# A change to a kernel

A Trainium2 kernel in raw Bass. Each change is traced through the code before it is run; then its result is given, and at the end why.

## The inputs

From the reference program:

~~~python
kernel_name = 'mk_adj_resnorm_d2_adj_r2_b9aadf'
_drawn_inputs = setup_inputs
def setup_inputs(seed: int=0):
    np.random.seed(seed)
    _w = jnp.asarray
    def _rec_inputs():
        import jax
        import jax.numpy as jnp
        _gk = jax.random.key(seed)
        x = 7.22e-05 + 1 * jax.random.normal(jax.random.fold_in(_gk, 1), (16, 512, 256), jnp.float32)
        _a = jax.random.bernoulli(jax.random.fold_in(_gk, 2), 0.00390625, (16, 512, 512))
        _a = jnp.logical_or(_a, jnp.swapaxes(_a, -1, -2))
        _a = jnp.logical_or(_a, jnp.eye(512, dtype=bool))
        _af = _a.astype(jnp.float32)
        _af = _af * jax.random.uniform(jax.random.fold_in(_gk, 3), (16, 512, 512), jnp.float32, 0.05, 1)
        adj = _af
        return (x, adj)
    x, adj = _rec_inputs()
    def _L0_gnn_setup():
        import jax, jax.numpy as jnp
        import numpy as np
        key = jax.random.key(seed)
        k1, k2, k3 = jax.random.split(key, 3)
        B, N, F, D = (8, 1024, 256, 256)
        x = jax.random.normal(k1, (B, N, F), dtype=jnp.float32)
        a = jax.random.uniform(k2, (B, N, N), dtype=jnp.float32)
        kernel = jax.random.normal(k3, (F, D), dtype=jnp.float32) * (1.0 / np.sqrt(F))
        return {'x': x, 'a': a, 'kernel': kernel}
    _L0_gnn_all = _L0_gnn_setup()
    _L0_gnn_in = {k: v for k, v in _L0_gnn_all.items() if k in ('kernel',)}
    del _L0_gnn_all
    def _L1_gnn_setup():
        import jax, jax.numpy as jnp
        import numpy as np
        B, N, D = (8, 1024, 256)
        key = jax.random.key(seed)
        ks = jax.random.split(key, 8)
        scale = 0.5 / np.sqrt(D)
        x = jax.random.normal(ks[0], (B, N, D), dtype=jnp.float32)
        adj = jax.random.uniform(ks[1], (B, N, N), dtype=jnp.float32)
        Wq_w = jax.random.normal(ks[2], (D, D), dtype=jnp.float32) * scale
        Wk_w = jax.random.normal(ks[3], (D, D), dtype=jnp.float32) * scale
        Wv_w = jax.random.normal(ks[4], (D, D), dtype=jnp.float32) * scale
        Wq_b = jnp.zeros((D,), dtype=jnp.float32)
        Wk_b = jnp.zeros((D,), dtype=jnp.float32)
        Wv_b = jnp.zeros((D,), dtype=jnp.float32)
        return {'x': x, 'adj': adj, 'Wq_w': Wq_w, 'Wq_b': Wq_b, 'Wk_w': Wk_w, 'Wk_b': Wk_b, 'Wv_w': Wv_w, 'Wv_b': Wv_b}
    _L1_gnn_all = _L1_gnn_setup()
    _L1_gnn_in = {k: v for k, v in _L1_gnn_all.items() if k in ('Wq_w', 'Wq_b', 'Wk_w', 'Wk_b', 'Wv_w', 'Wv_b')}
    del _L1_gnn_all
    return {'x': x, 'adj': adj, 'L0_gnn_kernel': _L0_gnn_in['kernel'], 'L1_gnn_Wq_w': _L1_gnn_in['Wq_w'], 'L1_gnn_Wq_b': _L1_gnn_in['Wq_b'], 'L1_gnn_Wk_w': _L1_gnn_in['Wk_w'], 'L1_gnn_Wk_b': _L1_gnn_in['Wk_b'], 'L1_gnn_Wv_w': _L1_gnn_in['Wv_w'], 'L1_gnn_Wv_b': _L1_gnn_in['Wv_b']}
def setup_inputs(seed=0):
    import zlib
    import numpy as np
    out = dict(_drawn_inputs(seed))
    spreads = {'L1_gnn_Wq_b': (0.0, 0.1), 'L1_gnn_Wk_b': (0.0, 0.1), 'L1_gnn_Wv_b': (0.0, 0.1)}
    factors = {}
    for name, (base, spread) in spreads.items():
        noise = np.random.default_rng([zlib.crc32(name.encode()), seed]).standard_normal(out[name].shape)
        drawn = base * np.exp(spread * noise) if base else spread * noise
        out[name] = jnp.asarray(drawn.astype(out[name].dtype))
    for name, factor in factors.items():
        out[name] = (out[name] * factor).astype(out[name].dtype)
    return out
~~~

## The kernel

This version passes the check below. Parts that the changes do not touch are left out, as marked.

~~~python
import concourse.bass as bass
from concourse import mybir
from contextlib import ExitStack
P = 128
GRAPHS = 16
NODES = 512
FEATURES = 256
BLOCKS = NODES // P
CHUNKS = FEATURES // P
HALF = NODES // 2
VCOLS = FEATURES + 2
BANK = 512
EPS = 1e-5
def build(nc, x, adj_t, w0, wq_bq, wk, wv_t, bq_rep, bk_col, bv_rep, identity, out):
    f32, f32r = mybir.dt.float32, mybir.dt.float32r
    ALU, ACT, AX = mybir.AluOpType, mybir.ActivationFunctionType, mybir.AxisListType
    with ExitStack() as ctx:
        def sbuf(name, shape, dtype=f32):
            return ctx.enter_context(nc.sbuf_tensor(name, shape, dtype))
        def sem(name):
            return ctx.enter_context(nc.semaphore(name))
        adj = sbuf("adj", [P, 2, BLOCKS, NODES])
        xin = sbuf("xin", [P, 2, BLOCKS, FEATURES])
        adj_h = sbuf("adj_h", [P, BLOCKS, NODES], f32r)
        adj_l = sbuf("adj_l", [P, BLOCKS, NODES], f32r)
        x_h = sbuf("x_h", [P, BLOCKS, FEATURES], f32r)
        x_l = sbuf("x_l", [P, BLOCKS, FEATURES], f32r)
        t_h = sbuf("t_h", [P, 2, CHUNKS, HALF], f32r)
        t_l = sbuf("t_l", [P, 2, CHUNKS, HALF], f32r)
        r = sbuf("r", [P, BLOCKS, FEATURES])
# ... lines 31 to 36 left out
        v_h = sbuf("v_h", [P, BLOCKS, VCOLS], f32r)
        v_l = sbuf("v_l", [P, BLOCKS, VCOLS], f32r)
# ... lines 39 to 41 left out
        wgt_h = sbuf("wgt_h", [P, BLOCKS, NODES], f32r)
        wgt_l = sbuf("wgt_l", [P, BLOCKS, NODES], f32r)
        u = sbuf("u", [P, BLOCKS, FEATURES])
        yout = sbuf("yout", [P, 2, BLOCKS, FEATURES])
# ... lines 46 to 58 left out
        rstd2 = sbuf("rstd2", [P, BLOCKS])
        shift2 = sbuf("shift2", [P, BLOCKS])
# ... lines 61 to 76 left out
        psum = ctx.enter_context(nc.psum_tensor("psum", [P, 8, BANK], f32))
        Y_BANK = [0, 1]
        V_BANK = 2
        S_BANK = [6, 7, 0, 1]
        T_BANK = [2, 3]
        O_BANK = [4, 5]
        X1T_BANK = [4, 5]
        Q_BANK = [6, 7, 3, 2]
        FOLD_BANK = [0, 1]
        BIAS_BANK = 6
        x_in = [sem("x_in0"), sem("x_in1")]
        adj_in = [sem("adj_in0"), sem("adj_in1")]
        adj0_in = [sem(f"adj0_in{k}") for k in range(BLOCKS)]
        stored = [sem("stored0"), sem("stored1")]
        last_stored = [sem("last_stored0"), sem("last_stored1")]
        w0_in, wk_in, wq_in, wv_in, bv_in, id_in = (
# ... lines 93 to 95 left out
        fold_mm, bias_mm, bias_out = sem("fold_mm"), sem("bias_mm"), sem("bias_out")
        wqkh_out, wqkl_out = sem("wqkh_out"), sem("wqkl_out")
        wvc_out, wvh_out, wvl_out = sem("wvc_out"), sem("wvh_out"), sem("wvl_out")
        xh_out, xl_out = sem("xh_out"), sem("xl_out")
        adjh_out, adjl_out = sem("adjh_out"), sem("adjl_out")
        t_mm, th_out, tl_out = sem("t_mm"), sem("th_out"), sem("tl_out")
        o_mm, r_out = sem("o_mm"), sem("r_out")
# ... lines 103 to 105 left out
        shift1_out, x1_out, x1_out_act = sem("shift1_out"), sem("x1_out"), sem("x1_out_act")
        x1b_out = sem("x1b_out")
        x1t_mm, x1th_out, x1tl_out = sem("x1t_mm"), sem("x1th_out"), sem("x1tl_out")
        y_mm, yh_out, yl_out = sem("y_mm"), sem("yh_out"), sem("yl_out")
        v_mm, vh_out, vl_out = sem("v_mm"), sem("vh_out"), sem("vl_out")
        c_out = sem("c_out")
        s_mm, exp_out = sem("s_mm"), sem("exp_out")
        wgt_out, wgth_out, wgtl_out = sem("wgt_out"), sem("wgth_out"), sem("wgtl_out")
        q_mm, rsum_out, u_out = sem("q_mm"), sem("rsum_out"), sem("u_out")
        mv2_out, var2_out, rstd2_out, shift2_out = sem("mv2_out"), sem("var2_out"), sem("rstd2_out"), sem("shift2_out")
        norm_out = sem("norm_out")
        def reach(engine, semaphore, i, m, each, nth):
            value = m * each + nth
            if isinstance(i, int):
                if i * each + value > 0:
                    engine.wait_ge(semaphore, i * each + value)
            else:
                engine.wait_ge(semaphore, i * each + value)
        def reach_dma(engine, by_parity, i, m, earlier=0):
            value = 16 * (m // 2 + 1 - earlier)
            if isinstance(i, int):
                if 8 * i + value > 0:
                    engine.wait_ge(by_parity[m % 2], 8 * i + value)
            else:
                engine.wait_ge(by_parity[m % 2], i * 8 + value)
        def exists(i, m):
            return not isinstance(i, int) or 0 <= i + m < GRAPHS
        def is_first(i, m):
            return isinstance(i, int) and i + m == 0
        def is_last(i, m):
            return isinstance(i, int) and i + m == GRAPHS - 1
        def each_turn(engine, turn):
            for b in range(-1, 2):
                turn(0, b)
            with engine.Fori(1, GRAPHS // 2 - 1) as pair:
                for m in range(2):
                    turn(pair * 2, m)
            for b in range(GRAPHS - 2, GRAPHS + 1):
                turn(0, b)
        def graph(dram, i, m):
            return dram[bass.ds(i + m, 1), :, :].rearrange("g p n -> (g p) n")
        def passes(high, low, moving_high, moving_low):
            return ((high, moving_high), (high, moving_low), (low, moving_high))
        def low_last(high, low, moving_high, moving_low):
            return ([(high, mv, c) for c in range(CHUNKS) for mv in (moving_high, moving_low)]
                    + [(low, moving_high, c) for c in range(CHUNKS)])
        block = ctx.enter_context(nc.Block())
        @block.sync
        def _(sp):
            def load_x(i, m):
                sp.dma_start(xin[:, m % 2].rearrange("p k f -> p (k f)"), graph(x, i, m)).then_inc(x_in[m % 2], 16)
            def store_pair(pair):
                cols = slice(2 * pair * FEATURES, 2 * (pair + 1) * FEATURES)
                sp.dma_start(out[GRAPHS - 1, :, cols],
                             yout[:, (GRAPHS - 1) % 2, 2 * pair:2 * pair + 2, :].rearrange("p k f -> p (k f)")
                             ).then_inc(last_stored[pair], 16)
            def load_adj(i, m):
                sp.dma_start(adj[:, m % 2].rearrange("p k n -> p (k n)"), graph(adj_t, i, m)).then_inc(adj_in[m % 2], 16)
            load_x(0, 0)
            for k in range(BLOCKS):
                sp.dma_start(adj[:, 0, k, :], adj_t[0, :, k * NODES:(k + 1) * NODES]).then_inc(adj0_in[k], 16)
            for tile, dram, loaded in ((w0_f, w0, w0_in), (wk_f, wk, wk_in), (wq_f, wq_bq, wq_in), (wv_f, wv_t, wv_in)):
                sp.dma_start(tile[:, :, :].rearrange("p k f -> p (k f)"), dram).then_inc(loaded, 16)
            sp.dma_start(ident[:, :], identity).then_inc(id_in, 16)
            sp.dma_start(bkc[:, :], bk_col).then_inc(bk_in, 16)
            sp.dma_start(bqr[:, :, :].rearrange("p k f -> p (k f)"), bq_rep).then_inc(bqr_in, 16)
            sp.dma_start(bv[:, :], bv_rep).then_inc(bv_in, 16)
            load_x(0, 1)
            load_adj(0, 1)
            def turn(i, m):
                if exists(i, m) and exists(i, m + 2):
                    reach(sp, r_out, i, m, 2, 2)
                    load_x(i, m + 2)
                if exists(i, m - 1):
                    if is_last(i, m - 1):
                        sp.wait_ge(norm_out, 2 * GRAPHS)
                        store_pair(1)
                    else:
                        reach(sp, norm_out, i, m - 1, 2, 2)
                        sp.dma_start(graph(out, i, m - 1), yout[:, (m - 1) % 2].rearrange("p k f -> p (k f)")
                                     ).then_inc(stored[(m - 1) % 2], 16)
                if exists(i, m) and exists(i, m + 2):
                    reach(sp, wgt_out, i, m, 4, 4)
                    load_adj(i, m + 2)
                if is_last(i, m):
                    sp.wait_ge(norm_out, 2 * GRAPHS - 1)
                    store_pair(0)
            each_turn(sp, turn)
            sp.wait_ge(stored[0], 16 * GRAPHS // 2)
            sp.wait_ge(stored[1], 16 * (GRAPHS // 2 - 1))
            for pair in range(2):
                sp.wait_ge(last_stored[pair], 16)
        @block.tensor
        def _(pe):
            def fold_weights():
                pe.wait_ge(wk_in, 16)
                pe.wait_ge(wq_in, 16)
                for c in range(CHUNKS):
                    for o in range(CHUNKS):
                        last = nc.tensor.matmul(psum[:, FOLD_BANK[c], 0:VCOLS], wk_f[:, o, c * P:(c + 1) * P],
                                                wq_f[:, o, :], start=(o == 0), stop=(o == CHUNKS - 1))
                last.then_inc(fold_mm, 1)
            def fold_biases():
                pe.wait_ge(bk_in, 16)
                pe.wait_ge(bqr_in, 16)
                for c in range(CHUNKS):
                    for o in range(CHUNKS):
                        nc.tensor.matmul(psum[:, BIAS_BANK, c:c + 1], wq_f[:, o, c * P:(c + 1) * P], bkc[:, o:o + 1],
                                         start=(o == 0), stop=(o == CHUNKS - 1))
                for o in range(CHUNKS):
                    last = nc.tensor.matmul(psum[:, BIAS_BANK, CHUNKS:CHUNKS + 1], bqr[:, o, :], bkc[:, o:o + 1],
                                            start=(o == 0), stop=(o == CHUNKS - 1))
                last.then_inc(bias_mm, 1)
# ... lines 219 to 230 left out
            def make_v(i, m):
                reach(pe, u_out, i, m - 1, 4, 4)
                for k in range(BLOCKS):
                    rows = slice(k * P, (k + 1) * P)
                    for n, (st, mv, c) in enumerate(low_last(x1t_h, x1t_l, wv_h, wv_l)):
                        last = nc.tensor.matmul(psum[:, V_BANK + k, 0:VCOLS], st[:, c, rows], mv[:, c, :],
                                                start=(n == 0), stop=(n == 3 * CHUNKS - 1))
                    if k % 2:
                        last.then_inc(v_mm, 1)
            def make_scores(i, m):
                reach(pe, yh_out, i, m, 2, 2)
                reach(pe, yl_out, i, m, 2, 2)
                for k in range(BLOCKS):
                    rows = slice(k * P, (k + 1) * P)
                    for n, (st, mv, c) in enumerate(low_last(y_h, y_l, x1t_h, x1t_l)):
                        last = nc.tensor.matmul(psum[:, S_BANK[k], :], st[:, c, rows], mv[:, c, :],
                                                start=(n == 0), stop=(n == 3 * CHUNKS - 1))
                    last.then_inc(s_mm, 1)
            def make_t(i, m):
                reach(pe, xh_out, i, m, 1, 1)
                reach(pe, xl_out, i, m, 1, 1)
                reach(pe, vl_out, i, m - 1, 2, 2)
                for half in range(2):
                    nodes = slice(half * HALF, (half + 1) * HALF)
                    for f in range(CHUNKS):
                        cols = slice(f * P, (f + 1) * P)
                        for k in range(BLOCKS):
                            if half == 0 and f == 0:
                                reach(pe, adjh_out, i, m, 4, k + 1)
                                reach(pe, adjl_out, i, m, 4, k + 1)
                            for n, (st, mv) in enumerate(passes(x_h, x_l, adj_h, adj_l)):
                                last = nc.tensor.matmul(psum[:, T_BANK[half], f * HALF:(f + 1) * HALF],
                                                        st[:, k, cols], mv[:, k, nodes],
                                                        start=(k == 0 and n == 0), stop=(k == BLOCKS - 1 and n == 2))
                    last.then_inc(t_mm, 1)
            def make_o(i, m):
                for half in range(2):
                    reach(pe, th_out, i, m, 2, half + 1)
                    for k in range(2):
                        rows = slice(k * P, (k + 1) * P)
                        for n, (st, mv, c) in enumerate(low_last(t_h, t_l, w0_h, w0_l)):
                            if k == 0 and n == 2 * CHUNKS:
                                reach(pe, tl_out, i, m, 2, half + 1)
                            last = nc.tensor.matmul(psum[:, O_BANK[half], k * FEATURES:(k + 1) * FEATURES],
                                                    st[:, half, c, rows], mv[:, c, :],
                                                    start=(n == 0), stop=(n == 3 * CHUNKS - 1))
                    last.then_inc(o_mm, 1)
            def make_attention(i, m, q):
                if q == 0:
                    reach(pe, vh_out, i, m, 2, 2)
                    reach(pe, vl_out, i, m, 2, 2)
                rows = slice(q * P, (q + 1) * P)
                for k in range(BLOCKS):
                    if q == 0:
                        reach(pe, wgth_out, i, m, 4, k + 1)
                        reach(pe, wgtl_out, i, m, 4, k + 1)
                    for n, (st, mv) in enumerate(passes(wgt_h, wgt_l, v_h, v_l)):
                        last = nc.tensor.matmul(psum[:, Q_BANK[q], 0:VCOLS], st[:, k, rows], mv[:, k, :],
                                                start=(k == 0 and n == 0), stop=(k == BLOCKS - 1 and n == 2))
                last.then_inc(q_mm, 1)
            def make_x1t(i, m):
                for k in range(BLOCKS):
                    if k % 2 == 0:
                        reach(pe, x1_out, i, m, 2, k // 2 + 1)
                    else:
                        reach(pe, x1_out_act, i, m, 2, k // 2 + 1)
                    for c in range(CHUNKS):
                        last = nc.tensor.transpose(psum[:, X1T_BANK[c], k * P:(k + 1) * P],
                                                   x1[:, k, c * P:(c + 1) * P], ident[:, :])
                last.then_inc(x1t_mm, 1)
            def turn(i, m):
                if exists(i, m):
                    if is_first(i, m):
                        pe.wait_ge(wqkh_out, 1)
                        pe.wait_ge(wqkl_out, 1)
                    make_y(i, m)
                    if is_first(i, m):
                        pe.wait_ge(wvh_out, 1)
                        pe.wait_ge(wvl_out, 1)
                    make_v(i, m)
                    make_scores(i, m)
                if exists(i, m + 1):
                    make_t(i, m + 1)
                    if is_first(i, m + 1):
                        pe.wait_ge(w0h_out, 1)
                        pe.wait_ge(w0l_out, 1)
                    make_o(i, m + 1)
                    if is_first(i, m + 1):
                        fold_weights()
                if exists(i, m):
                    for q in range(3):
                        make_attention(i, m, q)
                if exists(i, m + 1):
                    if is_first(i, m + 1):
                        pe.wait_ge(id_in, 16)
                    make_x1t(i, m + 1)
                    if is_first(i, m + 1):
                        fold_biases()
                if exists(i, m):
                    make_attention(i, m, 3)
            each_turn(pe, turn)
        @block.scalar
        def _(act):
            flat = lambda t: t[:, :, :].rearrange("p a b -> p (a b)")
            nc.scalar.preload_act_table(ACT.Exp)
            def split_x(i, m):
                reach_dma(act, x_in, i, m)
                nc.scalar.activation(flat(x_h), xin[:, m % 2].rearrange("p k f -> p (k f)"), ACT.Copy).then_inc(xh_out, 1)
            def split_adj(i, m, k):
                if is_first(i, m):
                    act.wait_ge(adj0_in[k], 16)
                elif k == 0:
                    reach_dma(act, adj_in, i, m, earlier=(m + 1) % 2)
                nc.scalar.activation(adj_h[:, k, :], adj[:, m % 2, k, :], ACT.Copy).then_inc(adjh_out, 1)
            split_x(0, 0)
            def normalise(i, m, pair):
                reach(act, shift2_out, i, m, 2, pair + 1)
                if pair == 0:
                    reach_dma(act, stored, i, m - 2)
                for k in (2 * pair, 2 * pair + 1):
                    last = nc.scalar.activation(yout[:, m % 2, k, :], u[:, k, :], ACT.Identity,
                                                bias=shift2[:, k:k + 1], scale=rstd2[:, k:k + 1])
                last.then_inc(norm_out, 1)
            def turn(i, m):
                now, after = exists(i, m), exists(i, m + 1)
                if after:
                    split_adj(i, m + 1, 0)
                    split_adj(i, m + 1, 1)
                for fo in range(CHUNKS):
                    if now:
                        if is_first(i, m) and fo == 0:
                            act.wait_ge(bias_out, 1)
                        reach(act, y_mm, i, m, 2, fo + 1)
                        nc.scalar.activation(y_h[:, fo, :], psum[:, Y_BANK[fo], :], ACT.Identity,
                                             bias=y_bias[:, fo:fo + 1]).then_inc(yh_out, 1)
                    if after:
                        split_adj(i, m + 1, 2 + fo)
                if is_first(i, m + 1):
                    act.wait_ge(w0_in, 16)
                    nc.scalar.activation(flat(w0_h), flat(w0_f), ACT.Copy).then_inc(w0h_out, 1)
                if now:
                    for pair in range(2):
                        reach(act, v_mm, i, m, 2, pair + 1)
                        nc.scalar.activation(v_h[:, 2 * pair:2 * pair + 2, 0:FEATURES],
                                             psum[:, V_BANK + 2 * pair:V_BANK + 2 * pair + 2, 0:FEATURES],
                                             ACT.Copy).then_inc(vh_out, 1)
                if exists(i, m - 1) and not is_last(i, m):
                    if not is_last(i, m - 1):
                        normalise(i, m - 1, 0)
                    normalise(i, m - 1, 1)
                def split_weights(k):
                    reach(act, wgt_out, i, m, 4, k + 1)
                    nc.scalar.activation(wgt_h[:, k, :], wgt[:, k, :], ACT.Copy).then_inc(wgth_out, 1)
# ... lines 384 to 392 left out
                if after:
                    for half in range(2):
                        reach(act, t_mm, i, m + 1, 2, half + 1)
                        nc.scalar.activation(t_h[:, half].rearrange("p c n -> p (c n)"), psum[:, T_BANK[half], :],
                                             ACT.Copy).then_inc(th_out, 1)
                if exists(i, m + 2) and exists(i, m + 1):
                    split_x(i, m + 2)
                if after:
                    for half in range(2):
                        k = 2 * half + 1
                        reach(act, shift1_out, i, m + 1, 2, half + 1)
                        nc.scalar.activation(x1[:, k, :], r[:, k, :], ACT.Identity, bias=shift1[:, k:k + 1],
                                             scale=mrstd1[:, k:k + 1]).then_inc(x1_out_act, 1)
                if is_first(i, m + 1):
                    act.wait_ge(fold_mm, 1)
                    nc.scalar.activation(wqk_h[:, :, :], psum[:, 0:2, 0:FEATURES], ACT.Copy).then_inc(wqkh_out, 1)
                    act.wait_ge(wvc_out, 1)
                    nc.scalar.activation(flat(wv_h), flat(wv_f), ACT.Copy).then_inc(wvh_out, 1)
                if after:
                    reach(act, x1t_mm, i, m + 1, 1, 1)
# ... lines 413 to 420 left out
        def _(dve):
# ... lines 422 to 425 left out
            nc.vector.memset(as32(v_h[:, :, FEATURES + 1:VCOLS]), 0.0)
            nc.vector.memset(as32(v_l[:, :, FEATURES:VCOLS]), 0.0)
            def find_mask(i, m):
                reach_dma(dve, x_in, i, m)
                nc.vector.tensor_reduce(xmax[:, :], xin[:, m % 2], AX.X, ALU.max,
                                        apply_absolute_value=True).then_inc(mask_max, 1)
                reach(dve, mask_max, i, m, 1, 1)
                nc.vector.tensor_scalar(mask[:, :], xmax[:, :], 0.0, None, ALU.is_gt).then_inc(mask_out, 1)
            def add_attention(i, m, queries):
                for q in queries:
                    reach(dve, q_mm, i, m, 4, q + 1)
                    nc.vector.reciprocal(rsum[:, q:q + 1], psum[:, Q_BANK[q], FEATURES:FEATURES + 1]).then_inc(rsum_out, 1)
                if queries[0] == 0:
                    reach(dve, x1b_out, i, m, 1, 1)
                for q in queries:
                    reach(dve, rsum_out, i, m, 4, q + 1)
                    nc.vector.scalar_tensor_tensor(u[:, q, :], psum[:, Q_BANK[q], 0:FEATURES], rsum[:, q:q + 1],
                                                   x1b[:, q, :], ALU.mult, ALU.add).then_inc(u_out, 1)
            def sum_statistics(i, m, queries):
                for q in queries:
                    reach(dve, u_out, i, m, 4, q + 1)
                    nc.vector.bn_stats(stats2[:, q, :], u[:, q, :])
            def find_variances(i, m, pairs):
                dve.drain()
                for pair in pairs:
                    for q in (2 * pair, 2 * pair + 1):
                        last = nc.vector.bn_aggr(mv2[:, q, :], stats2[:, q, :])
                    last.then_inc(mv2_out, 1)
                for pair in pairs:
                    blocks = slice(2 * pair, 2 * pair + 2)
                    reach(dve, mv2_out, i, m, 2, pair + 1)
                    nc.vector.tensor_scalar(var2[:, blocks], mv2[:, blocks, 1], EPS, None, ALU.add).then_inc(var2_out, 1)
            def find_shift(i, m, pair):
                blocks = slice(2 * pair, 2 * pair + 2)
                reach(dve, rstd2_out, i, m, 2, pair + 1)
                nc.vector.scalar_tensor_tensor(shift2[:, blocks], mv2[:, blocks, 0], -1.0, rstd2[:, blocks],
                                               ALU.mult, ALU.mult).then_inc(shift2_out, 1)
            def turn(i, m):
                now, after = exists(i, m), exists(i, m + 1)
                if exists(i, m - 1):
                    if is_last(i, m - 1):
                        for q in (2, 3):
                            add_attention(i, m - 1, (q,))
                            sum_statistics(i, m - 1, (q,))
                        find_variances(i, m - 1, (1,))
                        find_shift(i, m - 1, 1)
                    else:
                        add_attention(i, m - 1, (2, 3))
                        sum_statistics(i, m - 1, (0, 1))
                if is_first(i, m + 1):
                    for k in range(BLOCKS):
                        dve.wait_ge(adjh_out, k + 1)
                        nc.vector.tensor_tensor(adj_l[:, k, :], adj[:, 0, k, :], as32(adj_h[:, k, :]),
                                                ALU.subtract).then_inc(adjl_out, 1)
                for fo in range(CHUNKS):
                    if now:
# ... lines 482 to 503 left out
                def split_weights(k):
                    reach(dve, wgth_out, i, m, 4, k + 1)
                    nc.vector.tensor_tensor(wgt_l[:, k, :], wgt[:, k, :], as32(wgt_h[:, k, :]),
                                            ALU.subtract).then_inc(wgtl_out, 1)
                if now:
                    for k in range(BLOCKS):
                        reach(dve, exp_out, i, m, 4, k + 1)
                        nc.vector.tensor_tensor(wgt[:, k, :], expo[:, k, :], adj[:, m % 2, k, :],
                                                ALU.mult).then_inc(wgt_out, 1)
                        if k:
                            split_weights(k - 1)
                    split_weights(BLOCKS - 1)
                if after:
                    for half in range(2):
                        reach(dve, th_out, i, m + 1, 2, half + 1)
                        nc.vector.tensor_tensor(t_l[:, half].rearrange("p c n -> p (c n)"), psum[:, T_BANK[half], :],
                                                as32(t_h[:, half].rearrange("p c n -> p (c n)")),
                                                ALU.subtract).then_inc(tl_out, 1)
                    for half in range(2):
                        blocks = slice(2 * half, 2 * half + 2)
                        reach(dve, o_mm, i, m + 1, 2, half + 1)
                        nc.vector.scalar_tensor_tensor(r[:, blocks, :].rearrange("p k f -> p (k f)"),
                                                       psum[:, O_BANK[half], :], 0.0,
                                                       xin[:, (m + 1) % 2, blocks, :].rearrange("p k f -> p (k f)"),
                                                       ALU.max, ALU.add).then_inc(r_out, 1)
                        reach(dve, r_out, i, m + 1, 2, half + 1)
                        for k in (2 * half, 2 * half + 1):
# ... lines 531 to 554 left out
                if is_first(i, m + 1):
                    dve.wait_ge(wqkh_out, 1)
                    nc.vector.tensor_tensor(wqk_l[:, :, :], psum[:, 0:2, 0:FEATURES], as32(wqk_h[:, :, :]),
                                            ALU.subtract).then_inc(wqkl_out, 1)
                    dve.wait_ge(wv_in, 16)
                    nc.vector.tensor_copy(wv_f[:, :, FEATURES], psum[:, 0:2, FEATURES]).then_inc(wvc_out, 1)
                if after:
                    for c in range(CHUNKS):
                        reach(dve, x1th_out, i, m + 1, 2, c + 1)
                        nc.vector.tensor_tensor(x1t_l[:, c, :], psum[:, X1T_BANK[c], :], as32(x1t_h[:, c, :]),
                                                ALU.subtract).then_inc(x1tl_out, 1)
                if is_last(i, m):
                    sum_statistics(i, m, (0, 1))
                    find_variances(i, m, (0,))
                    find_shift(i, m, 0)
                if is_first(i, m + 1):
                    dve.wait_ge(bias_mm, 1)
                    nc.vector.tensor_copy(bqbk[:, :], psum[:, BIAS_BANK, CHUNKS:CHUNKS + 1])
                    nc.vector.tensor_copy(y_bias[:, :], psum[:, BIAS_BANK, 0:CHUNKS]).then_inc(bias_out, 1)
            each_turn(dve, turn)
        @block.gpsimd
        def _(pool):
            flat = lambda t: t[:, :, :].rearrange("p a b -> p (a b)")
            as32 = lambda ap: ap.bitcast(f32)
            def split_x(i, m):
                reach(pool, xh_out, i, m, 1, 1)
                nc.gpsimd.tensor_tensor(flat(x_l), xin[:, m % 2].rearrange("p k f -> p (k f)"), as32(flat(x_h)),
                                        ALU.subtract).then_inc(xl_out, 1)
            def find_deviation(i, m, pair):
                blocks = slice(2 * pair, 2 * pair + 2)
                reach(pool, var2_out, i, m, 2, pair + 1)
                nc.gpsimd.tensor_tensor(rstd2[:, blocks], var2[:, blocks], neg_half[:, blocks],
                                        ALU.pow).then_inc(rstd2_out, 1)
            split_x(0, 0)
            pool.wait_ge(w0h_out, 1)
            nc.gpsimd.tensor_tensor(flat(w0_l), flat(w0_f), as32(flat(w0_h)), ALU.subtract).then_inc(w0l_out, 1)
            pool.wait_ge(const_set, 1)
            def turn(i, m):
                if exists(i, m - 1):
                    if not is_last(i, m - 1):
                        find_deviation(i, m - 1, 0)
                    find_deviation(i, m - 1, 1)
                if exists(i, m + 1) and not is_first(i, m + 1):
                    for k in range(BLOCKS):
                        reach(pool, adjh_out, i, m + 1, 4, k + 1)
                        nc.gpsimd.tensor_tensor(adj_l[:, k, :], adj[:, (m + 1) % 2, k, :], as32(adj_h[:, k, :]),
                                                ALU.subtract).then_inc(adjl_out, 1)
                if exists(i, m):
                    if is_first(i, m):
                        pool.wait_ge(bv_in, 16)
                    reach(pool, x1_out, i, m, 2, 2)
                    reach(pool, x1_out_act, i, m, 2, 2)
                    nc.gpsimd.tensor_tensor(x1b[:, :, :], x1[:, :, :],
                                            bv[:, :].unsqueeze(1).to_broadcast([P, BLOCKS, FEATURES]),
                                            ALU.add).then_inc(x1b_out, 1)
                if exists(i, m + 1):
                    for half in range(2):
                        blocks = slice(2 * half, 2 * half + 2)
                        reach(pool, var1_out, i, m + 1, 2, half + 1)
                        nc.gpsimd.tensor_tensor(rstd1[:, blocks], var1[:, blocks], neg_half[:, blocks],
                                                ALU.pow).then_inc(rstd1_out, 1)
                if is_first(i, m + 1):
                    pool.wait_ge(wvh_out, 1)
                    nc.gpsimd.tensor_tensor(flat(wv_l), flat(wv_f), as32(flat(wv_h)), ALU.subtract).then_inc(wvl_out, 1)
                if exists(i, m + 2) and exists(i, m + 1):
                    split_x(i, m + 2)
                if is_last(i, m):
                    find_deviation(i, m, 0)
            each_turn(pool, turn)
def kernel(x, adj, L0_gnn_kernel, L1_gnn_Wq_w, L1_gnn_Wq_b, L1_gnn_Wk_w, L1_gnn_Wk_b, L1_gnn_Wv_w, L1_gnn_Wv_b):
# ... lines 625 to 628 left out
    def by_partition(a):
        a = np.asarray(a)
        *lead, rows, n = a.shape
        a = a.reshape(*lead, rows // P, P, n)
        return np.ascontiguousarray(np.moveaxis(a, -3, -2).reshape(*lead, P, rows // P * n))
# ... lines 634 to 650 left out
    args = [nc.dram_tensor(f"in_{n}", a.shape, mb.dt.from_np(a.dtype), kind="ExternalInput").ap() for n, a in ins.items()]
    out = nc.dram_tensor("out", (GRAPHS, P, BLOCKS * FEATURES), mb.dt.float32, kind="ExternalOutput").ap()
# ... lines 653 to 657 left out
~~~

## The check

Each version is built for the chip and then run in the instruction-level simulator with its race detector on. The run must end, and the outputs must be finite and agree with the reference within bounds. A version can fail by a data race, a semaphore race, a deadlock, NaN or inf, wrong values, a read of memory that it has not written, or a refusal by the build. The simulator fills memory that was never written with NaN and refuses most reads of bytes that still belong to an earlier tile. The race detector takes semaphore waits and drains, with what follows from them, as order. Queue order serves between TensorE's matmuls and transposes, except in the row-tile case below; on another engine it does not order a compute instruction's write after an earlier compute instruction's read, whatever the distance. It also counts as data races, when nothing orders them, two engines on one PSUM bank and 32-partition quadrant, reads included; two matmuls from different row tiles of one tiling mode into one bank and quadrant; and two Pool instructions in which different Q7 cores both read or both write the same 16 partitions, the cores being counted from each operand's start partition. A wait on an engine's compute instruction covers its earlier compute instructions. Most reads of SBUF or PSUM bytes last written under another tensor's name are refused, padding included.

## Change 1, to the kernel above

~~~diff
--- before.py
+++ after.py
@@ -23,8 +23,8 @@
         xin = sbuf("xin", [P, 2, BLOCKS, FEATURES])
         adj_h = sbuf("adj_h", [P, BLOCKS, NODES], f32r)
         adj_l = sbuf("adj_l", [P, BLOCKS, NODES], f32r)
-        x_h = sbuf("x_h", [P, BLOCKS, FEATURES], f32r)
-        x_l = sbuf("x_l", [P, BLOCKS, FEATURES], f32r)
+        x_h = sbuf("x_h", [P, 2, BLOCKS, FEATURES], f32r)
+        x_l = sbuf("x_l", [P, 2, BLOCKS, FEATURES], f32r)
         t_h = sbuf("t_h", [P, 2, CHUNKS, HALF], f32r)
         t_l = sbuf("t_l", [P, 2, CHUNKS, HALF], f32r)
         r = sbuf("r", [P, BLOCKS, FEATURES])
@@ -79,6 +79,7 @@
         V_BANK = 2
         S_BANK = [6, 7, 0, 1]
         T_BANK = [2, 3]
+        T0_BANK = [[2, 3], [6, 7]]
         O_BANK = [4, 5]
         X1T_BANK = [4, 5]
         Q_BANK = [6, 7, 3, 2]
@@ -86,6 +87,7 @@
         BIAS_BANK = 6
         x_in = [sem("x_in0"), sem("x_in1")]
         adj_in = [sem("adj_in0"), sem("adj_in1")]
+        x0_in = [sem(f"x0_in{k}") for k in range(BLOCKS)]
         adj0_in = [sem(f"adj0_in{k}") for k in range(BLOCKS)]
         stored = [sem("stored0"), sem("stored1")]
         last_stored = [sem("last_stored0"), sem("last_stored1")]
@@ -96,6 +98,7 @@
         fold_mm, bias_mm, bias_out = sem("fold_mm"), sem("bias_mm"), sem("bias_out")
         wqkh_out, wqkl_out = sem("wqkh_out"), sem("wqkl_out")
         wvc_out, wvh_out, wvl_out = sem("wvc_out"), sem("wvh_out"), sem("wvl_out")
+        x0h_out, x0l_out = sem("x0h_out"), sem("x0l_out")
         xh_out, xl_out = sem("xh_out"), sem("xl_out")
         adjh_out, adjl_out = sem("adjh_out"), sem("adjl_out")
         t_mm, th_out, tl_out = sem("t_mm"), sem("th_out"), sem("tl_out")
@@ -113,7 +116,7 @@
         wgt_out, wgth_out, wgtl_out = sem("wgt_out"), sem("wgth_out"), sem("wgtl_out")
         q_mm, rsum_out, u_out = sem("q_mm"), sem("rsum_out"), sem("u_out")
         mv2_out, var2_out, rstd2_out, shift2_out = sem("mv2_out"), sem("var2_out"), sem("rstd2_out"), sem("shift2_out")
-        norm_out = sem("norm_out")
+        norm_out, norm_out_dve = sem("norm_out"), sem("norm_out_dve")
         def reach(engine, semaphore, i, m, each, nth):
             value = m * each + nth
             if isinstance(i, int):
@@ -144,6 +147,10 @@
                 turn(0, b)
         def graph(dram, i, m):
             return dram[bass.ds(i + m, 1), :, :].rearrange("g p n -> (g p) n")
+        def t_in_psum(i, m, half):
+            if is_first(i, m):
+                return psum[:, T0_BANK[half][0]:T0_BANK[half][0] + CHUNKS, 0:HALF]
+            return psum[:, T_BANK[half], :].rearrange("p (c n) -> p c n", c=CHUNKS)
         def passes(high, low, moving_high, moving_low):
             return ((high, moving_high), (high, moving_low), (low, moving_high))
         def low_last(high, low, moving_high, moving_low):
@@ -161,8 +168,8 @@
                              ).then_inc(last_stored[pair], 16)
             def load_adj(i, m):
                 sp.dma_start(adj[:, m % 2].rearrange("p k n -> p (k n)"), graph(adj_t, i, m)).then_inc(adj_in[m % 2], 16)
-            load_x(0, 0)
             for k in range(BLOCKS):
+                sp.dma_start(xin[:, 0, k, :], x[0, :, k * FEATURES:(k + 1) * FEATURES]).then_inc(x0_in[k], 16)
                 sp.dma_start(adj[:, 0, k, :], adj_t[0, :, k * NODES:(k + 1) * NODES]).then_inc(adj0_in[k], 16)
             for tile, dram, loaded in ((w0_f, w0, w0_in), (wk_f, wk, wk_in), (wq_f, wq_bq, wq_in), (wv_f, wv_t, wv_in)):
                 sp.dma_start(tile[:, :, :].rearrange("p k f -> p (k f)"), dram).then_inc(loaded, 16)
@@ -179,6 +186,7 @@
                 if exists(i, m - 1):
                     if is_last(i, m - 1):
                         sp.wait_ge(norm_out, 2 * GRAPHS)
+                        sp.wait_ge(norm_out_dve, 1)
                         store_pair(1)
                     else:
                         reach(sp, norm_out, i, m - 1, 2, 2)
@@ -246,23 +254,37 @@
                         last = nc.tensor.matmul(psum[:, S_BANK[k], :], st[:, c, rows], mv[:, c, :],
                                                 start=(n == 0), stop=(n == 3 * CHUNKS - 1))
                     last.then_inc(s_mm, 1)
+            def add_to_t(bank, parity, half, f, k):
+                nodes = slice(half * HALF, (half + 1) * HALF)
+                cols = slice(f * P, (f + 1) * P)
+                for n, (st, mv) in enumerate(passes(x_h, x_l, adj_h, adj_l)):
+                    last = nc.tensor.matmul(bank, st[:, parity, k, cols], mv[:, k, nodes],
+                                            start=(k == 0 and n == 0), stop=(k == BLOCKS - 1 and n == 2))
+                return last
             def make_t(i, m):
-                reach(pe, xh_out, i, m, 1, 1)
-                reach(pe, xl_out, i, m, 1, 1)
-                reach(pe, vl_out, i, m - 1, 2, 2)
-                for half in range(2):
-                    nodes = slice(half * HALF, (half + 1) * HALF)
-                    for f in range(CHUNKS):
-                        cols = slice(f * P, (f + 1) * P)
-                        for k in range(BLOCKS):
-                            if half == 0 and f == 0:
-                                reach(pe, adjh_out, i, m, 4, k + 1)
-                                reach(pe, adjl_out, i, m, 4, k + 1)
-                            for n, (st, mv) in enumerate(passes(x_h, x_l, adj_h, adj_l)):
-                                last = nc.tensor.matmul(psum[:, T_BANK[half], f * HALF:(f + 1) * HALF],
-                                                        st[:, k, cols], mv[:, k, nodes],
-                                                        start=(k == 0 and n == 0), stop=(k == BLOCKS - 1 and n == 2))
-                    last.then_inc(t_mm, 1)
+                if is_first(i, m):
+                    for k in range(BLOCKS):
+                        pe.wait_ge(x0h_out, k + 1)
+                        pe.wait_ge(x0l_out, k + 1)
+                        pe.wait_ge(adjh_out, k + 1)
+                        pe.wait_ge(adjl_out, k + 1)
+                        for half in range(2):
+                            for f in range(CHUNKS):
+                                last = add_to_t(psum[:, T0_BANK[half][f], 0:HALF], 0, half, f, k)
+                            if k == BLOCKS - 1:
+                                last.then_inc(t_mm, 1)
+                else:
+                    reach(pe, xh_out, i, m, 1, 0)
+                    reach(pe, xl_out, i, m, 1, 0)
+                    reach(pe, vl_out, i, m - 1, 2, 2)
+                    for half in range(2):
+                        for f in range(CHUNKS):
+                            for k in range(BLOCKS):
+                                if half == 0 and f == 0:
+                                    reach(pe, adjh_out, i, m, 4, k + 1)
+                                    reach(pe, adjl_out, i, m, 4, k + 1)
+                                last = add_to_t(psum[:, T_BANK[half], f * HALF:(f + 1) * HALF], m % 2, half, f, k)
+                        last.then_inc(t_mm, 1)
             def make_o(i, m):
                 for half in range(2):
                     reach(pe, th_out, i, m, 2, half + 1)
@@ -275,29 +297,30 @@
                                                     st[:, half, c, rows], mv[:, c, :],
                                                     start=(n == 0), stop=(n == 3 * CHUNKS - 1))
                     last.then_inc(o_mm, 1)
-            def make_attention(i, m, q):
-                if q == 0:
+            def make_attention(i, m, queries, keys=range(BLOCKS)):
+                if queries[0] == 0:
                     reach(pe, vh_out, i, m, 2, 2)
                     reach(pe, vl_out, i, m, 2, 2)
-                rows = slice(q * P, (q + 1) * P)
-                for k in range(BLOCKS):
-                    if q == 0:
+                for k in keys:
+                    if queries[0] == 0:
                         reach(pe, wgth_out, i, m, 4, k + 1)
                         reach(pe, wgtl_out, i, m, 4, k + 1)
-                    for n, (st, mv) in enumerate(passes(wgt_h, wgt_l, v_h, v_l)):
-                        last = nc.tensor.matmul(psum[:, Q_BANK[q], 0:VCOLS], st[:, k, rows], mv[:, k, :],
-                                                start=(k == 0 and n == 0), stop=(k == BLOCKS - 1 and n == 2))
-                last.then_inc(q_mm, 1)
-            def make_x1t(i, m):
-                for k in range(BLOCKS):
-                    if k % 2 == 0:
-                        reach(pe, x1_out, i, m, 2, k // 2 + 1)
-                    else:
-                        reach(pe, x1_out_act, i, m, 2, k // 2 + 1)
+                    for q in queries:
+                        for n, (st, mv) in enumerate(passes(wgt_h, wgt_l, v_h, v_l)):
+                            last = nc.tensor.matmul(psum[:, Q_BANK[q], 0:VCOLS], st[:, k, q * P:(q + 1) * P], mv[:, k, :],
+                                                    start=(k == 0 and n == 0), stop=(k == BLOCKS - 1 and n == 2))
+                        if k == BLOCKS - 1:
+                            last.then_inc(q_mm, 1)
+            def make_x1t(i, m, half):
+                reach(pe, x1_out, i, m, 2, half + 1)
+                for k in (2 * half, 2 * half + 1):
+                    if k % 2:
+                        reach(pe, x1_out_act, i, m, 2, half + 1)
                     for c in range(CHUNKS):
                         last = nc.tensor.transpose(psum[:, X1T_BANK[c], k * P:(k + 1) * P],
                                                    x1[:, k, c * P:(c + 1) * P], ident[:, :])
-                last.then_inc(x1t_mm, 1)
+                if half == 1:
+                    last.then_inc(x1t_mm, 1)
             def turn(i, m):
                 if exists(i, m):
                     if is_first(i, m):
@@ -317,43 +340,51 @@
                     make_o(i, m + 1)
                     if is_first(i, m + 1):
                         fold_weights()
-                if exists(i, m):
+                if is_last(i, m):
+                    make_attention(i, m, (0, 1, 2))
+                    make_attention(i, m, (3,))
+                elif exists(i, m):
                     for q in range(3):
-                        make_attention(i, m, q)
+                        make_attention(i, m, (q,))
                 if exists(i, m + 1):
                     if is_first(i, m + 1):
                         pe.wait_ge(id_in, 16)
-                    make_x1t(i, m + 1)
+                    make_x1t(i, m + 1, 0)
+                    if exists(i, m):
+                        make_attention(i, m, (3,), (0,))
+                    make_x1t(i, m + 1, 1)
+                    if exists(i, m):
+                        make_attention(i, m, (3,), range(1, BLOCKS))
                     if is_first(i, m + 1):
                         fold_biases()
-                if exists(i, m):
-                    make_attention(i, m, 3)
             each_turn(pe, turn)
         @block.scalar
         def _(act):
             flat = lambda t: t[:, :, :].rearrange("p a b -> p (a b)")
             nc.scalar.preload_act_table(ACT.Exp)
             def split_x(i, m):
-                reach_dma(act, x_in, i, m)
-                nc.scalar.activation(flat(x_h), xin[:, m % 2].rearrange("p k f -> p (k f)"), ACT.Copy).then_inc(xh_out, 1)
+                reach_dma(act, x_in, i, m, earlier=(m + 1) % 2)
+                nc.scalar.activation(x_h[:, m % 2], xin[:, m % 2], ACT.Copy).then_inc(xh_out, 1)
             def split_adj(i, m, k):
-                if is_first(i, m):
-                    act.wait_ge(adj0_in[k], 16)
-                elif k == 0:
+                if k == 0:
                     reach_dma(act, adj_in, i, m, earlier=(m + 1) % 2)
                 nc.scalar.activation(adj_h[:, k, :], adj[:, m % 2, k, :], ACT.Copy).then_inc(adjh_out, 1)
-            split_x(0, 0)
+            for k in range(BLOCKS):
+                act.wait_ge(x0_in[k], 16)
+                nc.scalar.activation(x_h[:, 0, k], xin[:, 0, k], ACT.Copy).then_inc(x0h_out, 1)
+                act.wait_ge(adj0_in[k], 16)
+                nc.scalar.activation(adj_h[:, k, :], adj[:, 0, k, :], ACT.Copy).then_inc(adjh_out, 1)
             def normalise(i, m, pair):
                 reach(act, shift2_out, i, m, 2, pair + 1)
                 if pair == 0:
                     reach_dma(act, stored, i, m - 2)
-                for k in (2 * pair, 2 * pair + 1):
+                for k in ((3,) if is_last(i, m) and pair == 1 else (2 * pair, 2 * pair + 1)):
                     last = nc.scalar.activation(yout[:, m % 2, k, :], u[:, k, :], ACT.Identity,
                                                 bias=shift2[:, k:k + 1], scale=rstd2[:, k:k + 1])
                 last.then_inc(norm_out, 1)
             def turn(i, m):
                 now, after = exists(i, m), exists(i, m + 1)
-                if after:
+                if after and not is_first(i, m + 1):
                     split_adj(i, m + 1, 0)
                     split_adj(i, m + 1, 1)
                 for fo in range(CHUNKS):
@@ -363,7 +394,7 @@
                         reach(act, y_mm, i, m, 2, fo + 1)
                         nc.scalar.activation(y_h[:, fo, :], psum[:, Y_BANK[fo], :], ACT.Identity,
                                              bias=y_bias[:, fo:fo + 1]).then_inc(yh_out, 1)
-                    if after:
+                    if after and not is_first(i, m + 1):
                         split_adj(i, m + 1, 2 + fo)
                 if is_first(i, m + 1):
                     act.wait_ge(w0_in, 16)
@@ -393,10 +424,9 @@
                 if after:
                     for half in range(2):
                         reach(act, t_mm, i, m + 1, 2, half + 1)
-                        nc.scalar.activation(t_h[:, half].rearrange("p c n -> p (c n)"), psum[:, T_BANK[half], :],
-                                             ACT.Copy).then_inc(th_out, 1)
-                if exists(i, m + 2) and exists(i, m + 1):
-                    split_x(i, m + 2)
+                        nc.scalar.activation(t_h[:, half], t_in_psum(i, m + 1, half), ACT.Copy).then_inc(th_out, 1)
+                        if half == 0 and exists(i, m + 2):
+                            split_x(i, m + 2)
                 if after:
                     for half in range(2):
                         k = 2 * half + 1
@@ -426,7 +456,11 @@
             nc.vector.memset(as32(v_h[:, :, FEATURES + 1:VCOLS]), 0.0)
             nc.vector.memset(as32(v_l[:, :, FEATURES:VCOLS]), 0.0)
             def find_mask(i, m):
-                reach_dma(dve, x_in, i, m)
+                if is_first(i, m):
+                    for k in range(BLOCKS):
+                        dve.wait_ge(x0_in[k], 16)
+                else:
+                    reach_dma(dve, x_in, i, m, earlier=(m + 1) % 2)
                 nc.vector.tensor_reduce(xmax[:, :], xin[:, m % 2], AX.X, ALU.max,
                                         apply_absolute_value=True).then_inc(mask_max, 1)
                 reach(dve, mask_max, i, m, 1, 1)
@@ -467,8 +501,14 @@
                         for q in (2, 3):
                             add_attention(i, m - 1, (q,))
                             sum_statistics(i, m - 1, (q,))
+                            if q == 2:
+                                find_shift(i, m - 1, 0)
                         find_variances(i, m - 1, (1,))
                         find_shift(i, m - 1, 1)
+                        dve.wait_ge(shift2_out, 2 * GRAPHS)
+                        reach_dma(dve, stored, i, m - 3)
+                        nc.vector.tensor_scalar(yout[:, (m - 1) % 2, 2, :], u[:, 2, :], rstd2[:, 2:3], shift2[:, 2:3],
+                                                ALU.mult, ALU.add).then_inc(norm_out_dve, 1)
                     else:
                         add_attention(i, m - 1, (2, 3))
                         sum_statistics(i, m - 1, (0, 1))
@@ -516,8 +556,7 @@
                 if after:
                     for half in range(2):
                         reach(dve, th_out, i, m + 1, 2, half + 1)
-                        nc.vector.tensor_tensor(t_l[:, half].rearrange("p c n -> p (c n)"), psum[:, T_BANK[half], :],
-                                                as32(t_h[:, half].rearrange("p c n -> p (c n)")),
+                        nc.vector.tensor_tensor(t_l[:, half], t_in_psum(i, m + 1, half), as32(t_h[:, half]),
                                                 ALU.subtract).then_inc(tl_out, 1)
                     for half in range(2):
                         blocks = slice(2 * half, 2 * half + 2)
@@ -566,7 +605,6 @@
                 if is_last(i, m):
                     sum_statistics(i, m, (0, 1))
                     find_variances(i, m, (0,))
-                    find_shift(i, m, 0)
                 if is_first(i, m + 1):
                     dve.wait_ge(bias_mm, 1)
                     nc.vector.tensor_copy(bqbk[:, :], psum[:, BIAS_BANK, CHUNKS:CHUNKS + 1])
@@ -577,15 +615,17 @@
             flat = lambda t: t[:, :, :].rearrange("p a b -> p (a b)")
             as32 = lambda ap: ap.bitcast(f32)
             def split_x(i, m):
-                reach(pool, xh_out, i, m, 1, 1)
-                nc.gpsimd.tensor_tensor(flat(x_l), xin[:, m % 2].rearrange("p k f -> p (k f)"), as32(flat(x_h)),
+                reach(pool, xh_out, i, m, 1, 0)
+                nc.gpsimd.tensor_tensor(x_l[:, m % 2], xin[:, m % 2], as32(x_h[:, m % 2]),
                                         ALU.subtract).then_inc(xl_out, 1)
             def find_deviation(i, m, pair):
                 blocks = slice(2 * pair, 2 * pair + 2)
                 reach(pool, var2_out, i, m, 2, pair + 1)
                 nc.gpsimd.tensor_tensor(rstd2[:, blocks], var2[:, blocks], neg_half[:, blocks],
                                         ALU.pow).then_inc(rstd2_out, 1)
-            split_x(0, 0)
+            for k in range(BLOCKS):
+                pool.wait_ge(x0h_out, k + 1)
+                nc.gpsimd.tensor_tensor(x_l[:, 0, k], xin[:, 0, k], as32(x_h[:, 0, k]), ALU.subtract).then_inc(x0l_out, 1)
             pool.wait_ge(w0h_out, 1)
             nc.gpsimd.tensor_tensor(flat(w0_l), flat(w0_f), as32(flat(w0_h)), ALU.subtract).then_inc(w0l_out, 1)
             pool.wait_ge(const_set, 1)
@@ -607,6 +647,8 @@
                     nc.gpsimd.tensor_tensor(x1b[:, :, :], x1[:, :, :],
                                             bv[:, :].unsqueeze(1).to_broadcast([P, BLOCKS, FEATURES]),
                                             ALU.add).then_inc(x1b_out, 1)
+                if exists(i, m + 2) and exists(i, m + 1):
+                    split_x(i, m + 2)
                 if exists(i, m + 1):
                     for half in range(2):
                         blocks = slice(2 * half, 2 * half + 2)
@@ -616,8 +658,6 @@
                 if is_first(i, m + 1):
                     pool.wait_ge(wvh_out, 1)
                     nc.gpsimd.tensor_tensor(flat(wv_l), flat(wv_f), as32(flat(wv_h)), ALU.subtract).then_inc(wvl_out, 1)
-                if exists(i, m + 2) and exists(i, m + 1):
-                    split_x(i, m + 2)
                 if is_last(i, m):
                     find_deviation(i, m, 0)
             each_turn(pool, turn)
~~~

### Trace

1. Hunks in order.
- `x_h`, `x_l` get a parity axis.
- `T0_BANK` = [[2, 3], [6, 7]] is added.
- New semaphores: `x0_in` (4), `x0h_out`, `x0l_out`, `norm_out_dve`.
- `t_in_psum` picks the PSUM view for T.
- SP: graph 0's x is loaded in four blocks, and the final store waits on `norm_out_dve`.
- PE: `make_t` gets a first-graph form by key block. `make_attention` takes queries and keys, `make_x1t` takes a half, and the turn interleaves them.
- ACT: block splits in the prologue, `split_x` between the two `t_h` copies, and a last `normalise` of block 3 alone.
- DVE: `find_mask` waits, `find_shift(…, 0)` moved to turn 16, and a `tensor_scalar` into `yout`.
- Pool: block splits, and `split_x` moved ahead of `rstd1`.

2. DMA counts for x. Graph 0 no longer increments `x_in[0]`. With `earlier=(m + 1) % 2`, graph 2 waits for 16*(1+1-1) = 16, its first increment. In the loop at pair 1, graph 4 is i=2, m=2: 16 + 16 = 32, after graphs 2 and 4. Graph 5 is i=2, m=3: 16 + 32 = 48, after graphs 1, 3 and 5. `load_x` of graph 4 waits for `r_out` of graph 2, so no two loads on one semaphore overlap. For graph 0, `find_mask` waits on all four `x0_in`. The counts hold.

3. `xh_out` and `xl_out`. Graph g brings each to g. `reach(pe, xh_out, i, m, 1, 0)` asks 1 for graph 1 and 15 for graph 15; Pool asks the same of `xh_out`. Graph 0 uses `x0h_out` and `x0l_out` from 1 to 4. ACT's prologue raises `adjh_out` to 4 and turn -1 skips `split_adj`, so graph 1 still starts at 5.

4. Is `x_h[:, m % 2]` overwritten too early? In turn m ACT writes graph m+2 there after `reach(act, t_mm, i, m + 1, 2, 1)`. PE finished `make_t` of graph m before that increment, and that `make_t` had waited for Pool's `x_l` of graph m, so Pool's read of `x_h` is ordered too. The running half 1 of graph m+1 reads the other parity. Pool's write of `x_l` follows through `xh_out`. For graph 2 in turn 0, `x0l_out` plays the same part. Closed. Reloading `xin` waits for `r_out`, reached through `o_mm`, T and both splits.

5. First T. Blocks k=0..3 feed four groups in banks 2, 3, 6 and 7. Each group has its own bank, so `start` at k=0 clears no other group's bits, the hazard the Trainium skill's PSUM page warns about. `t_mm` rises to 1 after half 0's two groups and to 2 after half 1's. ACT copies `psum[:, 2:4, 0:HALF]`, shape [128, 2, 256], the shape of `t_h[:, 0]`. DVE waits for `th_out` before reading the same banks, so the two engines do not meet on one.

6. Who next writes banks 6 and 7? `fold_biases` writes bank 6, later than `make_o`, whose half 1 waits for `th_out` and `tl_out` at 2; both reads of banks 6 and 7 are then complete. `fold_weights` uses banks 0 and 1, `make_o` banks 4 and 5. In turn 0 `make_v` reuses banks 2 and 3 after the same waits.

7. `make_x1t`. Half 0 writes banks 4 and 5 after `x1_out` at 2g+1, the count that k=0 asked before; block 1 adds `x1_out_act` at 2g+1. Half 1 asks 2g+2 of each. Only half 1 raises `x1t_mm`. The DVE lines raising `x1_out` are left out, and the order before the first write of each bank is unaltered.

8. Query 3, key 0 between transposes. It writes bank 2, which held V and then T. V's reads are covered by `vh_out` and `vl_out` before query 0; T's by `make_o`. The transposes go to banks 4 and 5, so they disturb no bits of bank 2. Keys (0,) start the group; keys 1..3 end it and raise `q_mm` once. The weight waits were taken at query 0.

9. Last graph: `make_attention(i, m, (0, 1, 2))` goes key by key, so query 1 writes bank 7 at key 0, earlier than before. Bank 7 is `S_BANK[1]`, read by ACT's exponential of block 1. Does waiting for the first weights cover that read? PE waits `wgtl_out` at 61. DVE issues `split_weights(0)` only inside trip k=1, after `reach(dve, exp_out, i, m, 4, 2)`, that is 62. So `wgtl_out` at 61 follows the completed exponential of block 1. That settles bank 7, though ACT's own loop is left out. Bank 6 needs block 0 only. Bank 3 held V, covered by `vh_out` and `vl_out` at 32. `q_mm` rises 61, 62, 63 in query order at key 3, then 64.

10. Tail shift. `find_variances` for pair 0 stays in turn 15 and raises `var2_out` to 31; Pool raises `rstd2_out` to 31. DVE now makes shift pair 0 in turn 16 after query 2, waiting for 31. Could that block? Query 2 needs `q_mm` 63 from PE, which needs no normalisation of graph 15. ACT's normalise of pair 0 waits for `shift2_out` 31 (its call is in left-out lines), and SP's `store_pair(0)` follows it; neither is needed by DVE to reach that point. The removed `rstd2_out` wait ordered Pool only, and is retaken before `shift2` is computed.

11. New DVE write of `yout[:, 1, 2, :]`. `dve.wait_ge(shift2_out, 2 * GRAPHS)` asks 32, raised by `find_shift` of pair 1, so shift, the earlier DVE write of `u[:, 2, :]` and, through `rstd2_out` 32, Pool's rstd are complete. `reach_dma(dve, stored, i, m - 3)` with m=16 asks `stored[1]` for 16*7 = 112: graphs 1, 3, …, 13, the earlier users of that buffer. ACT writes only block 3, so no overlap. The formula u*rstd + shift matches ACT's. SP waits `norm_out` 32 and `norm_out_dve` 1 before storing both blocks.

12. Cycles through moved splits. ACT now waits for `x_in` of graph m+2 before half 1 of `t_h`; SP issues that load in turn m after `r_out` of graph m, finished in turn m-1. In turn -1 the load of graph 1 is unconditional. Pool's `split_x` before `rstd1` waits for `xh_out`, which needs only T half 0; T needs Pool's earlier `adj_l`. ACT does not need `rstd1` before that point in the printed lines. No cycle appears.

13. Legality and space. Pool touches SBUF only; ACT and DVE read PSUM with one tensor input from it. `x_h` and `x_l` grow by 8 KiB per partition together; the total cannot be formed from the printed lines.

14. Forecast. No step left a fault standing. The riskiest new access is query 1's early write of bank 7 in the last graph, closed by `reach(dve, exp_out, i, m, 4, k + 1)` ahead of `split_weights(k - 1)`. What remains uncertain is in left-out lines. A pass is expected.

Verdict before the run: it passes the check (chance of passing: 88 in 100).

### Result

The version passed the check.

## Why change 1 passed

A near version failed with a data race:

~~~text
RaceCondition: Single-core race (core 0)
WRITE(yout) without proper synchronization with prior op READ(yout) that updates stored1 to 112, but this WRITE only waited on stored1 >= 96. The prior op is SDMA packets on HWDGE queue of SP (qSPDynamicHW) engines 0,1,2,3,4,5,6,7,8,9,10,11,12,13,14,15 (#59 on engine 0).
Prior Instruction I-144 :  SP DMACopy wait:S[norm_out]>=28 out=[dt.float32@out_set+1703936:[[1024, 128], [1, 1024]]] in=[dt.float32@yout_set+1024:[[2048, 128], [1, 1024]]] queue=qSPDynamicHW mode=Copy oob_is_err=True cce_op=AluOpType.bypass single_packet=False ant_dge_precooked=True  update:S[stored1]+=16
[cut]
~~~

From that version to this one:

~~~diff
--- before.py
+++ after.py
@@ -80,5 +80,5 @@
         S_BANK = [6, 7, 0, 1]
         T_BANK = [2, 3]
-        T0_BANK = [[2, 6], [3, 7]]
+        T0_BANK = [[2, 3], [6, 7]]
         O_BANK = [4, 5]
         X1T_BANK = [4, 5]
@@ -150,5 +150,5 @@
         def t_in_psum(i, m, half):
             if is_first(i, m):
-                return psum[:, T0_BANK[half][0]::T0_BANK[half][1] - T0_BANK[half][0], 0:HALF]
+                return psum[:, T0_BANK[half][0]:T0_BANK[half][0] + CHUNKS, 0:HALF]
             return psum[:, T_BANK[half], :].rearrange("p (c n) -> p c n", c=CHUNKS)
         def passes(high, low, moving_high, moving_low):
@@ -507,4 +507,5 @@
                         find_shift(i, m - 1, 1)
                         dve.wait_ge(shift2_out, 2 * GRAPHS)
+                        reach_dma(dve, stored, i, m - 3)
                         nc.vector.tensor_scalar(yout[:, (m - 1) % 2, 2, :], u[:, 2, :], rstd2[:, 2:3], shift2[:, 2:3],
                                                 ALU.mult, ALU.add).then_inc(norm_out_dve, 1)
~~~

The place most easily broken is the new DVE write `yout[:, (m - 1) % 2, 2, :]` in turn 16. It puts graph 15's block 2 into parity 1, which graph 13 also used, and DVE had no earlier need to follow the output stores: ACT's `normalise` takes `reach_dma(act, stored, i, m - 2)` for its own writes only, and no printed DVE line waits for ACT's `norm_out`.

The added line `reach_dma(dve, stored, i, m - 3)` has m=16, so 13: it asks `stored[1]` for 16*(13//2+1) = 112, the stores of graphs 1, 3, 5, 7, 9, 11 and 13.

The near version lacks it. Its message names a WRITE(yout) that "only waited on stored1 >= 96" against a store that updates `stored1` to 112. That store, I-144, waits `norm_out` 28 = 2*14, writes out from element 1703936 = 13*131072, and reads yout at 1024, parity 1: graph 13. The 96 is ACT's wait for graph 13's own write, likely reaching DVE through other waits.

The deciding rule is the checker's: semaphore waits give order. The Trainium skill's DMA page likewise says data is settled only once the full increment has arrived.

On a chip. No chip run of this version is shown, and a pass in the simulator leaves that open.

The trace in hindsight. The forecast was right. Step 11 decided it: it recounts 112 for `stored[1]` correctly.

Step 11 is false in "ACT writes only block 3, so no overlap": for graph 15, `normalise` also writes blocks 0 and 1 in pair 0. Block 2 is still left to DVE, so the conclusion stands.

Step 14 called query 1's write of bank 7 the riskiest access; the near run broke on `yout` instead. Step 9's counts, 61 against 62, hold.

Steps 7, 9, 10 and 13 touch left-out lines: the raising of `x1_out`, ACT's exponential loop, the call of `normalise` for pair 0, and the space total. The pass settles those doubts for the check.

To carry over. When a write into a double-buffered store tile moves to another engine, check that this engine itself waits, directly or through other waits, for the last store that read that buffer, and compute the count.
